# A change to a kernel

A Trainium2 kernel in raw Bass for eight cores. Each change is traced through the code before it is run; then its result is given, and at the end why.

## The inputs

From the reference program:

~~~python
kernel_name = 'mk_seq_preln_d1_jaxref_1024_bda8b1'
def setup_inputs(seed: int = 0):
    np.random.seed(seed)
    _w = jnp.asarray
    def _L0_attn_setup():
        import jax, jax.numpy as jnp
        import numpy as np
        N_HEADS = 1
        LATENT_DIM = 1024
        SCALE = 1.0 / float(np.sqrt(LATENT_DIM * N_HEADS))
        key = jax.random.key(seed)
        kx, kq, ko = jax.random.split(key, 3)
        B, S, D = (4, 4096, 1024)
        x = jax.random.normal(kx, (B, S, D), dtype=jnp.float32)
        w_qkv = jax.random.normal(kq, (3 * N_HEADS * (LATENT_DIM // N_HEADS), D), dtype=jnp.float32) * 0.02
        w_o = jax.random.normal(ko, (LATENT_DIM, N_HEADS * (LATENT_DIM // N_HEADS)), dtype=jnp.float32) * 0.02
        return {'x': x, 'w_qkv': w_qkv, 'w_o': w_o}
    _L0_attn_in = _L0_attn_setup()
    def _L0_ffn_setup():
        import jax, jax.numpy as jnp
        import numpy as np
        EPS = 1e-06
        LN_EPS = 1e-05
        def _absmean_core(W):
            gamma = jnp.mean(jnp.abs(W)) + EPS
            Ws = W / gamma
            Wq = jnp.sign(Ws) * jnp.minimum(jnp.round(jnp.abs(Ws)), 1.0)
            return (Wq, gamma)
        @jax.custom_vjp
        def absmean(W):
            return _absmean_core(W)[0]
        def _absmean_fwd(W):
            Wq, gamma = _absmean_core(W)
            return (Wq, gamma)
        def _absmean_bwd(gamma, g):
            return (g / gamma,)
        absmean.defvjp(_absmean_fwd, _absmean_bwd)
        def layernorm(x, w, b, eps=LN_EPS):
            mu = jnp.mean(x, axis=-1, keepdims=True)
            var = jnp.mean((x - mu) ** 2, axis=-1, keepdims=True)
            return (x - mu) * jax.lax.rsqrt(var + eps) * w + b
        key = jax.random.key(seed)
        k1, k2, k3 = jax.random.split(key, 3)
        d, h = (1024, 4096)
        B, T = (8, 2048)
        return {'x': jax.random.normal(k1, (B, T, d), jnp.float32), 'W_fc': jax.random.normal(k2, (h, d), jnp.float32), 'ln_w': jnp.ones((h,), jnp.float32), 'ln_b': jnp.zeros((h,), jnp.float32), 'W_proj': jax.random.normal(k3, (d, h), jnp.float32)}
    _L0_ffn_in = _L0_ffn_setup()
    _d = {
        "L0_attn_x": _L0_attn_in["x"],
        "L0_attn_w_qkv": _L0_attn_in["w_qkv"],
        "L0_attn_w_o": _L0_attn_in["w_o"],
        "L0_ffn_W_fc": _L0_ffn_in["W_fc"],
        "L0_ffn_ln_w": _L0_ffn_in["ln_w"],
        "L0_ffn_ln_b": _L0_ffn_in["ln_b"],
        "L0_ffn_W_proj": _L0_ffn_in["W_proj"],
    }
    _x0 = _d["L0_attn_x"]
    _d["L0_attn_x"] = jax.random.normal(jax.random.fold_in(jax.random.key(seed), 1), (16, 2048, 1024), dtype=_x0.dtype)
    del _x0
    return _d
~~~

## The kernel

This version passes the check below. Parts that the changes do not touch are left out, as marked.

~~~python
import numpy as np
import concourse.bass as bass
import concourse.mybir as mybir
from concourse.bass_utils import run_bass_kernel_spmd
from contextlib import ExitStack
F32 = mybir.dt.float32
I32 = mybir.dt.int32
BF16 = mybir.dt.bfloat16
F16 = mybir.dt.float16
F8 = mybir.dt.float8e4
AX = mybir.AxisListType.X
OP = mybir.AluOpType
AF = mybir.ActivationFunctionType
NCORES = 8
NT = 4096
D = 1024
H = 4096
NB = 8
NJ = 32
EPS = 1e-5
QEPS = 1e-6
INV_H = 1.0 / 4096.0
INV_W = 1.0 / float(D * H)
LSCALE = 1024.0
XO = list(range(4, 16)) + list(range(4))
SCAN0, SCAN1 = 1, 26
def scan_pairs(j):
    if not SCAN0 <= j < SCAN1:
        return []
    n = SCAN1 - SCAN0
    return list(range(16 * (j - SCAN0) // n, 16 * (j - SCAN0 + 1) // n))
J_GP = 27
J_QP = 29
N_QP0 = NJ - J_QP
LA = 4
K_V = (0, 8, 10, 12, 14)
K_ABS = 8
def build_nc():
    nc = bass.Bass("TRN2", target_bir_lowering=False)
    dx = nc.dram_tensor("x", [NT, D], F32, kind="ExternalInput").ap()
    dwv = nc.dram_tensor("wv", [D, D], F32, kind="ExternalInput").ap()
    dwo = nc.dram_tensor("wo", [D, D], F32, kind="ExternalInput").ap()
    dwf = nc.dram_tensor("wf", [16, 128, 2048], F32, kind="ExternalInput").ap()
    dwp = nc.dram_tensor("wp", [H, D], F32, kind="ExternalInput").ap()
    dlnw = nc.dram_tensor("lnw", [128, 32], F32, kind="ExternalInput").ap()
    dlnb = nc.dram_tensor("lnb", [128, 32], F32, kind="ExternalInput").ap()
    dident = nc.dram_tensor("ident", [128, 128], F32, kind="ExternalInput").ap()
    dout = nc.dram_tensor("out", [NT, D], F32, kind="ExternalOutput").ap()
    xg = dx.rearrange("(g p) d -> g p d", p=128)
    og = dout.rearrange("(g p) d -> g p d", p=128)
    wvg = dwv.rearrange("(c p) d -> c p d", p=128)
    wog = dwo.rearrange("(c p) d -> c p d", p=128)
    wpg = dwp.rearrange("(j p) d -> j p d", p=128)
    es = ExitStack()
    ps = lambda n, w: es.enter_context(nc.psum_tensor(n, [128, w], F32))
    sem = lambda n: es.enter_context(nc.semaphore(n))
    top = [(nc.sbuf_base + 31) // 32 * 32]
    def at(n, shape, dt, offset):
        return nc.alloc_sbuf_tensor_at(n, shape, dt, offset=offset)
    def new(n, shape, dt, nbytes):
        o = top[0]
        top[0] += (nbytes + 31) // 32 * 32
        return at(n, shape, dt, o)
    with es:
        big = top[0]
        top[0] += 131072
        WF = at("WF", [128, NJ, D], F32, big)
        WO1 = at("WO1", [128, 4, D], F32, big + 114688)
        G = at("G", [128, NJ, 2, 512], F16, big)
        QP = at("QP", [128, NJ, D], F8, big + 65536)
        hi32 = big + 98304
        U = at("U", [128, D], F32, hi32)
        AV = [at(f"AV{k}", [128, D], F32, hi32 + 4096 * (1 + k)) for k in range(2)]
        ATT1 = at("ATT1", [128, D], F32, hi32 + 12288)
        XE = [at(f"XE{k}", [128, D], F32, hi32 + 16384 + 4096 * k) for k in range(2)]
        HLm = [at(f"HL{k}", [128, 2, D], F16, hi32 + 24576 + 4096 * k) for k in range(2)]
        wv_at = top[0]
        QF = new("QF", [128, NJ, D], F8, 32768)
        WV = at("WV", [128, 8, D], F32, wv_at)
        lt_at = top[0]
        LT = new("LT", [128, 2, 8, 512], F16, 16384)
        WO0 = at("WO0", [128, 4, D], F32, lt_at)
        XRT = new("XR", [128, 4, D], F32, 16384)
        XR = [XRT[:, k, :] for k in range(4)]
        XR2 = [XRT[:, 2 * k:2 * k + 2, :].rearrange("p k d -> p (k d)") for k in range(2)]
        XS = [at(f"XS{n}", [128, D], F32, wv_at + 4096 * n) for n in range(8)]
        XS += [at(f"XS{8 + n}", [128, D], F32, lt_at + 4096 * n) for n in range(4)] + XR
        ATT0 = new("ATT0", [128, D], F32, 4096)
        s_at = top[0]
        S1 = new("S1", [128, 512], F32, 2048)
        S2 = new("S2", [128, 512], F32, 2048)
        gt_at = top[0]
        GT = [new(f"GT{k}", [128, 512], F32, 2048) for k in range(2)]
        i16_at = top[0]
        GSQ = new("GSQ", [128, 512], F32, 2048)
        split = at("split", [128, 32], F32, i16_at + 512)
        ident16 = at("ident16", [128, 128], F16, i16_at)
        HL0 = [at("HLa", [128, 2, D], F16, gt_at), at("HLb", [128, 2, D], F16, s_at)]
        HL = lambda gr: (HL0 if gr < 4 else HLm)[gr % 2]
        ATT = [ATT0, ATT1]
        lnw = new("lnw_c", [128, 32], F32, 128)
        lnb = new("lnb_c", [128, 32], F32, 128)
        LW = new("LW", [128, NJ, 6], BF16, 384)
        ident = new("ident_c", [128, 128], F32, 512)
        small = new("small", [128, 156], F32, 624)
        _c = [0]
        def cols(n):
            a = _c[0]
            _c[0] += n
            return small[:, a:a + n]
        one = cols(1); selu = cols(1); selv = cols(1)
        mx = cols(1); icc = cols(1); cc = cols(1)
        bnp = cols(24); mv1 = cols(8); mv2 = cols(8)
        ve = cols(4); rc1 = cols(4); r1 = cols(4); nb1 = cols(4)
        rc2 = cols(4); r2 = cols(4); nb2 = cols(4)
        vcol = cols(8); acol = cols(8); kcol = cols(1)
        pscan = cols(32)
        gsum = cols(1); tf = cols(1); tp = cols(1)
        m3 = cols(4); t3 = cols(4); rc3 = cols(4); r3 = cols(4); r3c = cols(4); nmr = cols(4)
        FB = ps("FB", 2048)
        PB = ps("PB", 2048)
        F = [FB[:, 512 * k:512 * k + 512] for k in range(4)]
        P = [PB[:, 1024 * k:1024 * k + 1024] for k in range(2)]
        d_cfg = sem("d_cfg")
        d_ring = [sem(f"d_ring{k}") for k in range(4)]
        d_x = [sem(f"d_x{k}") for k in range(12)]
        d_wv = [sem(f"d_wv{k}") for k in range(4)]
        d_wo = [sem(f"d_wo{k}") for k in range(4)]
        d_wf = [sem(f"d_wf{k}") for k in range(16)]
        d_tr = [sem(f"d_tr{k}") for k in range(2)]
        d_xe = [sem(f"d_xe{k}") for k in range(2)]
        d_out = [sem(f"d_out{k}") for k in range(2)]
        v_cfg = sem("v_cfg"); v_mx = sem("v_mx"); v_lw = sem("v_lw")
        v_rc1 = sem("v_rc1"); v_v = sem("v_v"); v_a = sem("v_a"); v_wa = sem("v_wa"); v_att = sem("v_att")
        v_rc2 = sem("v_rc2"); v_l = sem("v_l"); v_lo = sem("v_lo")
        v_gf = sem("v_gf"); v_tf = sem("v_tf"); v_qf = sem("v_qf")
        v_gp = sem("v_gp"); v_tp = sem("v_tp"); v_qp = sem("v_qp")
        v_hi = sem("v_hi"); v_s2 = sem("v_s2"); v_g = sem("v_g"); v_ev = sem("v_ev"); v_i16 = sem("v_i16")
        v_uv = sem("v_uv"); v_uvs = sem("v_uvs")
        v_rc3 = sem("v_rc3"); v_pf = sem("v_pf"); v_rest = sem("v_rest")
        v_rc4 = sem("v_rc4"); v_nb4 = sem("v_nb4"); v_acc = sem("v_acc")
        a_r1 = sem("a_r1"); a_r2 = sem("a_r2"); a_hi = sem("a_hi"); a_r3 = sem("a_r3")
        a_scf = sem("a_scf"); a_sf = sem("a_sf"); a_scp = sem("a_scp"); a_sp = sem("a_sp")
        a_gelu = sem("a_gelu"); a_sq = sem("a_sq")
        a_r4 = sem("a_r4"); a_l4 = sem("a_l4")
        a_ev = sem("a_ev")
        p_tr = sem("p_tr"); p_mx = sem("p_mx"); p_sv = sem("p_sv"); p_vb = sem("p_vb"); p_ab = sem("p_ab")
        p_gf = sem("p_gf"); p_gp = sem("p_gp"); p_fc = sem("p_fc"); p_proj = sem("p_proj")
        p_stat = sem("p_stat"); p_uv = sem("p_uv"); p_uvs = sem("p_uvs"); p_svb = sem("p_svb")
        ring = []
        for b in range(1, NB):
# ... lines 152 to 154 left out
            if b == 3:
                ring += [("wa", n) for n in range(16)]
        at_ring = {what: 68 + m for m, what in enumerate(ring)}
        def landed(r):
            return d_ring[r % 4], 16 * (r // 4 + 1)
        def released(m):
            what, n = ring[m]
            if what == "ln2":
                return v_lo, n + 1
            if what == "att":
                return v_acc, n + 1
            return v_wa, 16 + n + 1
        block = es.enter_context(nc.Block())
        @block.sync
        def _(sync):
            sync.dma_start(out=ident[:], in_=dident[:]).then_inc(d_cfg, 16)
            sync.dma_start(out=lnw[:], in_=dlnw[:]).then_inc(d_cfg, 16)
            sync.dma_start(out=lnb[:], in_=dlnb[:]).then_inc(d_cfg, 16)
            for n in range(16):
                if n < 12:
                    sync.dma_start(out=XS[n][:], in_=xg[XO[n], :, :]).then_inc(d_x[n], 16)
                else:
                    sync.dma_start(out=XS[n][:], in_=xg[XO[n], :, :]).then_inc(d_ring[n - 12], 16)
            for k in range(4):
# ... lines 179 to 181 left out
            for k in range(4):
                WO, h = (WO0, k) if k < 2 else (WO1, k - 2)
                if k < 2:
                    sync.wait_ge(p_sv, 2 * k + 10)
# ... lines 186 to 192 left out
            def transposes(gr):
                sync.wait_ge(v_lo, gr + 1)
                for s in range(2):
                    sync.dma_start_transpose(out=LT[:, s, :, 128 * (gr % 4):128 * (gr % 4) + 128],
                                             in_=HL(gr)[:, s, :]).then_inc(d_tr[gr % 2], 16)
            for t in range(32):
                if t < 4:
                    sync.wait_ge(v_lo, t + 1)
                else:
                    sync.wait_ge(a_scp, (t - 4) // 2 + 1)
                r = 4 + t
                sync.dma_start(out=XR[r % 4][:], in_=wpg[t, :, :]).then_inc(d_ring[r % 4], 16)
            for u in range(32):
                if u < 4:
                    sync.wait_ge(a_scp, 15 + u // 2)
                else:
                    sync.wait_ge(v_qp, u - 3)
# ... lines 210 to 259 left out
        def _(scalar):
            def sign_f(j, n=1):
                if j == 0:
                    scalar.wait_ge(v_tf, 1)
                scalar.activation(out=QF[:, j:j + n, :], in_=WF[:, j:j + n, :], func=AF.Sign, saturate=False,
                                  bias=tf).then_inc(a_sf, n)
            def sign_p(u):
                s, v = landed(36 + u)
                scalar.wait_ge(s, v)
                if u == 0:
                    scalar.wait_ge(v_tp, 1)
                scalar.activation(out=QP[:, u, :], in_=XR[(36 + u) % 4][:], func=AF.Sign, saturate=False,
                                  bias=tp).then_inc(a_sp, 1)
            def ln2(b):
                scalar.wait_ge(v_rc2, b + 1)
                scalar.activation(out=r2, in_=rc2, func=AF.Sqrt, scale=LSCALE * LSCALE).then_inc(a_r2, 1)
                for g in range(4):
                    gr = 4 * b + g
                    r = at_ring[("ln2", gr)]
                    scalar.wait_ge(v_l, gr + 1)
                    if gr >= 6:
                        scalar.wait_ge(d_tr[gr % 2], 32 * (gr // 2 - 2))
                    scalar.activation(out=HL(gr)[:, 0, :], in_=XR[r % 4][:], func=AF.Copy).then_inc(a_hi, 1)
            def stats(b):
                scalar.wait_ge(v_rc3, b + 1)
                scalar.activation(out=r3, in_=rc3, func=AF.Sqrt).then_inc(a_r3, 1)
            def abs_f(k):
                if k in K_V:
                    return
                n = k - sum(v < k for v in K_V)
                scalar.wait_ge(d_wf[k], 16)
                if n >= 1:
                    scalar.wait_ge(a_scf, n)
                if k < 15:
                    scalar.activation(out=PB[:].rearrange("p (j d) -> p j d", j=2), in_=WF[:, 2 * k:2 * k + 2, :],
                                      func=AF.Abs, accum_out=pscan[:, k:k + 1]).then_inc(a_scf, 1)
                else:
                    scalar.activation(out=P[0], in_=WF[:, 31, :], func=AF.Abs,
                                      accum_out=pscan[:, 16:17]).then_inc(a_scf, 1)
            def hi_0(g):
                scalar.wait_ge(v_l, g + 1)
                if g >= 2:
                    scalar.wait_ge(p_tr, 4 * (g - 2) + 4)
                scalar.activation(out=HL(g)[:, 0, :], in_=XR[g][:], func=AF.Copy).then_inc(a_hi, 1)
            def evict_hi(g):
                for h in range(2):
                    u = 4 * g + h
                    scalar.wait_ge(p_tr, u + 1)
                    scalar.activation(out=LT[:, 0, 4 * h:4 * h + 4, 128 * g:128 * g + 128],
                                      in_=F[u % 3].rearrange("p (c t) -> p c t", t=128),
                                      func=AF.Copy).then_inc(a_ev, 1)
            scalar.preload_act_table(AF.Sqrt)
            for q in range(8):
                k = 2 * (q % 2)
                scalar.wait_ge(v_rc1, q + 1)
                scalar.activation(out=r1[:, k:k + 2], in_=rc1[:, k:k + 2], func=AF.Sqrt).then_inc(a_r1, 1)
            for k in range(K_ABS):
                abs_f(k)
            scalar.wait_ge(v_rc2, 1)
            scalar.activation(out=r2, in_=rc2, func=AF.Sqrt, scale=LSCALE * LSCALE).then_inc(a_r2, 1)
            hi_0(0)
            hi_0(1)
            evict_hi(0)
            hi_0(2)
            evict_hi(1)
            hi_0(3)
            evict_hi(2)
            evict_hi(3)
            for k in range(K_ABS, 16):
                abs_f(k)
            scalar.preload_act_table(AF.Gelu)
            for j in range(LA):
                sign_f(j)
            for b in range(NB):
                for j in range(NJ):
                    c = NJ * b + j
                    if b == 0 and j % 2 == 0 and j + LA < NJ:
                        sign_f(j + LA, 2)
                    scalar.wait_ge(p_fc, c + 1)
                    if c >= 2:
                        scalar.wait_ge(v_g, c - 1)
                    scalar.activation(out=GT[c % 2][:], in_=F[j % 4], func=AF.Gelu,
                                      scale=1.0 / LSCALE).then_inc(a_gelu, 1)
                    if c >= 1:
                        scalar.wait_ge(v_s2, c)
                    scalar.wait_ge(a_gelu, c + 1)
                    scalar.activation(out=GSQ[:], in_=GT[c % 2][:], func=AF.Square).then_inc(a_sq, 1)
                    if b == 0:
                        for k in scan_pairs(j):
                            for t in (2 * k, 2 * k + 1):
                                s, v = landed(4 + t)
                                scalar.wait_ge(s, v)
                            if k >= 1:
                                scalar.wait_ge(a_scp, k)
                            scalar.activation(out=PB[:], in_=XR2[k % 2], func=AF.Abs,
                                              accum_out=pscan[:, k:k + 1]).then_inc(a_scp, 1)
                        if j >= J_QP:
                            if j == J_QP:
                                scalar.wait_ge(v_qf, 24)
                            sign_p(j - J_QP)
                if b == 0:
                    for u in range(N_QP0, NJ):
                        sign_p(u)
                scalar.preload_act_table(AF.Sqrt)
                if b == 0:
                    stats(0)
                    ln2(1)
                else:
                    if b + 1 < NB:
                        ln2(b + 1)
                    stats(b)
                if b == 1:
                    for q in range(4):
                        scalar.wait_ge(v_rc4, q + 1)
                        scalar.activation(out=r1, in_=rc1, func=AF.Sqrt).then_inc(a_r4, 1)
                        scalar.wait_ge(v_nb4, q + 1)
                        scalar.wait_ge(a_r4, q + 1)
                        for g in range(4):
                            r = at_ring[("att", 4 * q + g)]
                            scalar.activation(out=XR[r % 4][:], in_=XR[r % 4][:], func=AF.Identity,
                                              scale=r1[:, g:g + 1], bias=nb1[:, g:g + 1]).then_inc(a_l4, 1)
                if b + 1 < NB:
                    scalar.preload_act_table(AF.Gelu)
        @block.tensor
        def _(tensor):
            def spread(col, out, signal):
                last = None
                for c in range(8):
                    last = tensor.matmul(out=out[:, 128 * c:128 * c + 128],
                                         lhsT=col[:, c:c + 1].to_broadcast([128, 128]),
                                         rhs=ident[:], start=True, stop=True, skip_group_check=True)
                last.then_inc(signal, 1)
            def sums(b):
                last = None
                for q in range(4):
                    for k, S in enumerate((S1, S2)):
                        last = tensor.matmul(out=F[2][:, 2 * q + k:2 * q + k + 1],
                                             lhsT=S[:, 128 * q:128 * q + 128], rhs=one,
                                             start=True, stop=True, skip_group_check=True)
                last.then_inc(p_stat, 1)
            ones = one.to_broadcast([128, 128])
            tensor.wait_ge(d_cfg, 48)
            tensor.wait_ge(v_mx, 1)
# ... lines 403 to 420 left out
            for g in range(4):
                for sp in range(2):
                    for h in range(2):
                        u = 4 * g + 2 * sp + h
                        if h == 0 and sp == 0:
                            tensor.wait_ge(a_hi, g + 1)
                        if h == 0 and sp == 1:
                            tensor.wait_ge(v_lo, g + 1)
                        if u >= 3:
                            w = u - 3
                            if w // 2 % 2 == 0:
                                tensor.wait_ge(a_ev, 2 * (w // 4) + w % 2 + 1)
                            else:
                                tensor.wait_ge(v_ev, 2 * (w // 4) + w % 2 + 1)
                        last = None
                        for c in range(4):
                            d = 4 * h + c
# ... lines 438 to 441 left out
            tensor.wait_ge(v_gf, 1)
            tensor.matmul(out=F[3][:, 0:1], lhsT=ones, rhs=gsum, start=True, stop=True).then_inc(p_gf, 1)
            for b in range(NB):
                for j in range(NJ):
                    c = NJ * b + j
                    if j == 0:
                        if b == 0:
                            tensor.wait_ge(a_ev, 8)
                            tensor.wait_ge(v_ev, 8)
                        else:
                            for k in range(2):
                                tensor.wait_ge(d_tr[k], 64 * b)
                        if b == 1:
                            tensor.wait_ge(v_uvs, 1)
                            tensor.wait_ge(v_pf, 3)
                        if b == 3:
                            tensor.wait_ge(v_att, 2)
                    if j == 2 and b >= 1:
                        tensor.wait_ge(v_rc3, b)
                    if b == 0:
                        tensor.wait_ge(v_qf, j + 1)
                    if c >= 4:
                        tensor.wait_ge(a_gelu, c - 3)
                    last = None
                    for d in range(8):
                        for s in range(2):
                            last = tensor.matmul(out=F[j % 4], lhsT=QF[:, j, 128 * d:128 * d + 128],
                                                 rhs=LT[:, s, d, :],
                                                 start=(d == 0 and s == 0), stop=(d == 7 and s == 1))
                    last.then_inc(p_fc, 1)
                    if b == 0 and j == J_GP:
                        tensor.wait_ge(v_gp, 1)
                        tensor.matmul(out=PB[:, 2044:2045], lhsT=ones, rhs=gsum,
                                      start=True, stop=True).then_inc(p_gp, 1)
                if b == 0:
                    O = [P[0], P[1], FB[:, 0:1024]]
                    tensor.wait_ge(v_tp, 1)
                    for j in range(NJ):
                        tensor.wait_ge(v_g, j + 1)
                        tensor.wait_ge(v_qp, j + 1)
                        if j == 0:
                            tensor.wait_ge(a_gelu, NJ)
                        for tg in range(3):
                            last = None
                            for s in range(2):
                                for hh in range(2):
                                    last = tensor.matmul(out=O[tg][:, 512 * hh:512 * hh + 512],
                                                         lhsT=G[:, j, s, 128 * tg:128 * tg + 128],
                                                         rhs=QP[:, j, 512 * hh:512 * hh + 512],
                                                         start=(j == 0 and s == 0), stop=(j == 31 and s == 1),
                                                         skip_group_check=True)
                            if j == 31:
                                last.then_inc(p_proj, 1)
                        if j == 0:
                            tensor.wait_ge(v_s2, NJ)
                            sums(0)
                    tensor.wait_ge(v_rc3, 1)
                    last = None
                    for j in range(NJ):
                        for hh in range(2):
                            q = 32 * (j % 4)
                            last = tensor.matmul(out=F[2 + hh][q:q + 6, :], lhsT=LW[:, j, :],
                                                 rhs=QP[:, j, 512 * hh:512 * hh + 512],
                                                 start=(j < 4), stop=(j >= 28), skip_group_check=True,
                                                 tile_position=(0, q))
                    last.then_inc(p_uv, 1)
                    tensor.wait_ge(v_pf, 1)
                    for j in range(NJ):
                        last = None
                        for s in range(2):
                            for hh in range(2):
                                last = tensor.matmul(out=P[0][:, 512 * hh:512 * hh + 512],
                                                     lhsT=G[:, j, s, 384:512],
                                                     rhs=QP[:, j, 512 * hh:512 * hh + 512],
                                                     start=(j == 0 and s == 0), stop=(j == 31 and s == 1),
                                                     skip_group_check=True)
                        if j == 31:
                            last.then_inc(p_proj, 1)
                        if j in (3, 9):
                            k = 0 if j == 3 else 1
                            tensor.wait_ge(v_uv, k + 1)
                            sel = (selu, selv)[k]
                            last = None
                            for hh in range(2):
                                last = tensor.matmul(out=F[2 + hh], lhsT=sel.to_broadcast([128, 128]),
# ... lines 527 to 529 left out
                    continue
                for tg in range(4):
                    n = 4 * b + tg
                    tensor.wait_ge(v_pf, n if n == 4 else n - 1)
                    halves = [(0,), (1,)] if n == 31 else [(0, 1)]
                    for part in halves:
                        last = None
                        for j in range(NJ):
                            if tg == 0:
                                tensor.wait_ge(v_g, NJ * b + j + 1)
                            for s in range(2):
                                for hh in part:
                                    last = tensor.matmul(out=P[tg % 2][:, 512 * hh:512 * hh + 512],
                                                         lhsT=G[:, j, s, 128 * tg:128 * tg + 128],
                                                         rhs=QP[:, j, 512 * hh:512 * hh + 512],
                                                         start=(j == 0 and s == 0), stop=(j == 31 and s == 1),
                                                         skip_group_check=True)
                        last.then_inc(p_proj, 1)
                    if tg == 0:
                        tensor.wait_ge(a_gelu, NJ * (b + 1))
                        sums(b)
                        if b == 2:
                            tensor.wait_ge(v_acc, 16)
                            for hh in range(2):
                                last = tensor.matmul(out=F[hh], lhsT=ones, rhs=ATT1[:, 512 * hh:512 * hh + 512],
                                                     start=True, stop=True)
                            last.then_inc(p_svb, 1)
                    if b == 2 and tg == 1:
                        tensor.wait_ge(v_v, 2)
                        spread(vcol, FB[:, 0:1024], p_vb)
                    if b == 2 and tg == 2:
                        tensor.wait_ge(v_a, 2)
                        spread(acol, FB[:, 0:1024], p_ab)
        @block.vector
        def _(vector):
            def group_stats(tile, out):
                vector.bn_stats(out=bnp[:, 0:6], in_=tile[:, 0:512])
                vector.bn_stats(out=bnp[:, 6:12], in_=tile[:, 512:1024])
                vector.drain()
                vector.bn_aggr(out=out, in_=bnp[:, 0:12])
            def split3(src, dst):
                vector.tensor_copy(out=dst(0), in_=src)
                vector.drain()
                vector.tensor_tensor(out=split[:], in0=src, in1=dst(0), op=OP.subtract)
                vector.drain()
                vector.tensor_copy(out=dst(1), in_=split[:])
                vector.drain()
                vector.tensor_tensor(out=dst(2), in0=split[:], in1=dst(1), op=OP.subtract)
            def attend(tile, row, col, c):
                return vector.scalar_tensor_tensor(out=tile, in0=tile, scalar=1.0, in1=row,
                                                   op0=OP.mult, op1=OP.mult, accum_out=col[:, c:c + 1])
            def ln2_l(b):
# ... lines 582 to 598 left out
                for g in range(4):
                    gr = 4 * b + g
                    r = gr if b == 0 else at_ring[("ln2", gr)]
                    vector.tensor_scalar(out=XR[r % 4][:], in0=XR[r % 4][:], scalar1=r2[:, g:g + 1],
                                         scalar2=nb2[:, g:g + 1], op0=OP.mult, op1=OP.add).then_inc(v_l, 1)
            def ln2_lo(gr):
                r = gr if gr < 4 else at_ring[("ln2", gr)]
                vector.wait_ge(v_l, gr + 1)
                vector.wait_ge(a_hi, gr + 1)
                vector.tensor_tensor(out=HL(gr)[:, 1, :], in0=XR[r % 4][:], in1=HL(gr)[:, 0, :],
                                     op=OP.subtract).then_inc(v_lo, 1)
            def ln2(b):
                ln2_l(b)
                for g in range(4):
                    ln2_lo(4 * b + g)
            def evict_lo(g):
                for h in range(2):
                    u = 4 * g + 2 + h
                    vector.wait_ge(p_tr, u + 1)
                    vector.tensor_copy(out=LT[:, 1, 4 * h:4 * h + 4, 128 * g:128 * g + 128],
                                       in_=F[u % 3].rearrange("p (c t) -> p c t", t=128)).then_inc(v_ev, 1)
            def abs_f(k):
                vector.wait_ge(d_wf[k], 16)
                vector.tensor_reduce(out=pscan[:, k:k + 1], in_=WF[:, 2 * k:2 * k + 2, :].rearrange("p j d -> p (j d)"),
                                     axis=AX, op=OP.add, apply_absolute_value=True)
            def quant_f(j, n=1):
                vector.wait_ge(a_sf, j + n)
                vector.scalar_tensor_tensor(out=QF[:, j:j + n, :], in0=WF[:, j:j + n, :], scalar=tf,
                                            in1=QF[:, j:j + n, :], op0=OP.is_gt, op1=OP.min,
                                            saturate=False).then_inc(v_qf, n)
            def quant_p(u):
                vector.wait_ge(a_sp, u + 1)
                vector.scalar_tensor_tensor(out=QP[:, u, :], in0=XR[(36 + u) % 4][:], scalar=tp, in1=QP[:, u, :],
                                            op0=OP.is_gt, op1=OP.min, saturate=False).then_inc(v_qp, 1)
            def threshold(src, out):
                vector.tensor_scalar(out=out, in0=src, scalar1=INV_W, scalar2=QEPS, op0=OP.mult, op1=OP.add)
                vector.drain()
                return vector.tensor_scalar(out=out, in0=out, scalar1=0.5, scalar2=None, op0=OP.mult)
# ... lines 637 to 654 left out
            def first(gr, ps):
                xe = XE[gr % 2]
                vector.wait_ge(d_xe[gr % 2], 16 * (gr // 2 + 1))
                vector.wait_ge(p_proj, gr + 1)
                vector.scalar_tensor_tensor(out=xe[:], in0=ps, scalar=r3c[:, gr:gr + 1], in1=xe[:],
                                            op0=OP.mult, op1=OP.add).then_inc(v_pf, 1)
            def rest(gr):
                xe = XE[gr % 2]
                vector.drain()
                vector.scalar_tensor_tensor(out=xe[:], in0=U[:], scalar=nmr[:, gr:gr + 1], in1=xe[:],
                                            op0=OP.mult, op1=OP.add)
                vector.drain()
                vector.tensor_tensor(out=xe[:], in0=xe[:], in1=AV[0][:], op=OP.add).then_inc(v_rest, 1)
            def epilogue(gr):
                tg, b = gr % 4, gr // 4
# ... lines 670 to 677 left out
                if gr < 31:
                    vector.wait_ge(p_proj, gr + 1)
                    vector.scalar_tensor_tensor(out=xe[:], in0=ps, scalar=r3c[:, tg:tg + 1], in1=xe[:],
                                                op0=OP.mult, op1=OP.add).then_inc(v_pf, 1)
                else:
                    for hh in range(2):
                        c = slice(512 * hh, 512 * hh + 512)
                        vector.wait_ge(p_proj, 32 + hh)
                        vector.scalar_tensor_tensor(out=xe[:, c], in0=ps[:, c], scalar=r3c[:, tg:tg + 1],
                                                    in1=xe[:, c], op0=OP.mult, op1=OP.add).then_inc(v_pf, 1)
            def second_batch(q):
                for g in range(4):
# ... lines 690 to 701 left out
                for g in range(4):
# ... lines 703 to 707 left out
                    else:
                        vector.drain()
                        vector.tensor_tensor(out=ATT1[:], in0=ATT1[:], in1=tile[:], op=OP.add).then_inc(v_acc, 1)
            vector.memset(one, 1.0)
            vector.wait_ge(d_cfg, 48)
# ... lines 713 to 722 left out
            vector.drain()
            vector.tensor_scalar(out=icc.bitcast(I32), in0=icc.bitcast(I32), scalar1=0x7F800000, scalar2=None,
                                 op0=OP.bitwise_and)
            vector.drain()
            vector.reciprocal(out=cc, in_=icc)
            vector.drain()
            vector.tensor_scalar(out=cc, in0=cc, scalar1=16.0, scalar2=None, op0=OP.mult)
            vector.tensor_scalar(out=icc, in0=icc, scalar1=0.0625, scalar2=None, op0=OP.mult)
            vector.drain()
            vector.tensor_scalar(out=lnw[:], in0=lnw[:], scalar1=cc, scalar2=None, op0=OP.mult)
            vector.drain()
            split3(lnw[:], lambda s: LW[:, :, s])
            vector.drain()
            split3(lnb[:], lambda s: LW[:, :, 3 + s])
            vector.drain()
            for q in range(8):
                m = 2 * (q % 2)
                for i in range(2):
                    n = 2 * q + i
                    if n < 12:
                        vector.wait_ge(d_x[n], 16)
                    else:
                        vector.wait_ge(d_ring[n - 12], 16)
                    vector.bn_stats(out=bnp[:, 12 * i:12 * i + 6], in_=XS[n][:, 0:512])
# ... lines 747 to 753 left out
                var = mv1[:, 2 * m:2 * m + 4].rearrange("p (g k) -> p g k", k=2)[:, :, 1]
                vector.tensor_scalar(out=ve[:, m:m + 2], in0=var, scalar1=EPS, scalar2=None, op0=OP.add)
                vector.drain()
                vector.reciprocal(out=rc1[:, m:m + 2], in_=ve[:, m:m + 2]).then_inc(v_rc1, 1)
            vector.wait_ge(p_sv, 16)
            vector.tensor_copy(out=kcol, in_=F[2][:, 0:1])
            vector.drain()
            vector.tensor_scalar(out=ATT0[:], in0=FB[:, 0:1024], scalar1=kcol, scalar2=None, op0=OP.subtract)
            vector.drain()
            for c in range(8):
# ... lines 764 to 767 left out
            for c in range(8):
                vector.wait_ge(d_wo[c // 2], 16)
                attend((WO0 if c < 4 else WO1)[:, c % 4, :], FB[:, 0:1024], acol, c).then_inc(v_wa, 1)
            vector.drain().then_inc(v_a, 1)
            abs_f(0)
            vector.wait_ge(p_ab, 1)
            vector.tensor_copy(out=ATT0[:], in_=FB[:, 0:1024]).then_inc(v_att, 1)
            vector.drain()
            ln2_l(0)
            ln2_lo(0)
            ln2_lo(1)
            evict_lo(0)
            ln2_lo(2)
            evict_lo(1)
            ln2_lo(3)
            evict_lo(2)
            evict_lo(3)
            for k in K_V[1:]:
                abs_f(k)
            vector.wait_ge(d_wf[15], 16)
            vector.tensor_reduce(out=pscan[:, 15:16], in_=WF[:, 30, :], axis=AX, op=OP.add, apply_absolute_value=True)
            vector.wait_ge(a_scf, 16 - len(K_V))
            vector.drain()
            vector.reduce_sum(out=gsum, in_=pscan[:, 0:17], axis=AX).then_inc(v_gf, 1)
            vector.wait_ge(p_gf, 1)
            threshold(F[3][:, 0:1], tf).then_inc(v_tf, 1)
            for j in range(LA):
                quant_f(j)
            for b in range(NB):
                for j in range(NJ):
                    c = NJ * b + j
                    vector.wait_ge(a_gelu, c + 1)
                    g = GT[c % 2]
                    vector.tensor_scalar(out=G[:, j, 0, :], in0=g[:], scalar1=lnw[:, j:j + 1], scalar2=None,
                                         op0=OP.mult).then_inc(v_hi, 1)
                    if b == 0 and j % 2 == 0 and j + LA < NJ:
                        quant_f(j + LA, 2)
                    vector.wait_ge(a_sq, c + 1)
                    if j == 0:
                        if b >= 1:
                            vector.wait_ge(p_stat, b)
                        vector.tensor_copy(out=S1[:], in_=g[:])
                        vector.tensor_copy(out=S2[:], in_=GSQ[:]).then_inc(v_s2, 1)
                    else:
                        vector.tensor_tensor(out=S1[:], in0=S1[:], in1=g[:], op=OP.add)
                        vector.tensor_tensor(out=S2[:], in0=S2[:], in1=GSQ[:], op=OP.add).then_inc(v_s2, 1)
                    vector.wait_ge(v_hi, c + 1)
                    vector.scalar_tensor_tensor(out=G[:, j, 1, :], in0=g[:], scalar=lnw[:, j:j + 1],
                                                in1=G[:, j, 0, :], op0=OP.mult, op1=OP.subtract).then_inc(v_g, 1)
                    if b == 0:
                        if j == SCAN1 - 1:
                            vector.wait_ge(a_scp, 16)
                            vector.reduce_sum(out=gsum, in_=pscan[:, 0:16], axis=AX).then_inc(v_gp, 1)
                        if j == J_GP:
                            vector.wait_ge(p_gp, 1)
                            threshold(PB[:, 2044:2045], tp).then_inc(v_tp, 1)
                        if j >= J_QP:
                            quant_p(j - J_QP)
                if b == 0:
                    for u in range(N_QP0, NJ):
                        quant_p(u)
                    stats(0)
                    ln2(1)
                    first(0, P[0])
                    first(1, P[1])
                    vector.wait_ge(p_uv, 1)
                    vector.tensor_copy(out=AV[1][:], in_=FB[:, 1024:2048]).then_inc(v_uv, 1)
                    vector.wait_ge(p_uvs, 1)
                    vector.tensor_copy(out=U[:], in_=FB[:, 1024:2048]).then_inc(v_uv, 1)
                    vector.wait_ge(p_uvs, 2)
                    vector.tensor_copy(out=AV[1][:], in_=FB[:, 1024:2048]).then_inc(v_uvs, 1)
                    vector.drain()
                    vector.tensor_tensor(out=AV[0][:], in0=AV[1][:], in1=ATT0[:], op=OP.add)
                    rest(0)
                    rest(1)
                    first(2, FB[:, 0:1024])
                    rest(2)
                    epilogue(3)
                    continue
                if b + 1 < NB:
                    ln2(b + 1)
                stats(b)
                epilogue(4 * b)
# ... lines 851 to 874 left out
                if b == 2:
                    vector.wait_ge(p_ab, 2)
                    vector.tensor_copy(out=ATT1[:], in_=FB[:, 0:1024]).then_inc(v_att, 1)
                    vector.drain()
                    vector.tensor_tensor(out=AV[1][:], in0=AV[1][:], in1=ATT1[:], op=OP.add)
                    vector.drain()
                epilogue(4 * b + 3)
    return nc
_NC_CACHE = None
def kernel(L0_attn_x, L0_attn_w_qkv, L0_attn_w_o, L0_ffn_W_fc, L0_ffn_ln_w,
# ... lines 885 to 891 left out
    wp = np.ascontiguousarray(np.asarray(L0_ffn_W_proj, dtype=np.float32).T)
    lnw = np.ascontiguousarray(np.asarray(L0_ffn_ln_w, dtype=np.float32).reshape(32, 128).T)
    lnb = np.ascontiguousarray(np.asarray(L0_ffn_ln_b, dtype=np.float32).reshape(32, 128).T)
    ident = np.eye(128, dtype=np.float32)
    if _NC_CACHE is None:
        _NC_CACHE = build_nc()
# ... lines 898 to 909 left out
~~~

## The check

Each version is built for the chip and then run in the instruction-level simulator with its race detector on. The run must end, and the outputs must be finite and agree with the reference within bounds. A version can fail by a data race, a semaphore race, a deadlock, NaN or inf, wrong values, a read of memory that it has not written, or a refusal by the build. The simulator fills memory that was never written with NaN and refuses most reads of bytes that still belong to an earlier tile. The race detector takes semaphore waits and drains, with what follows from them, as order. Queue order serves between TensorE's matmuls and transposes, except in the row-tile case below; on another engine it does not order a compute instruction's write after an earlier compute instruction's read, whatever the distance. It also counts as data races, when nothing orders them, two engines on one PSUM bank and 32-partition quadrant, reads included; two matmuls from different row tiles of one tiling mode into one bank and quadrant; and two Pool instructions in which different Q7 cores both read or both write the same 16 partitions, the cores being counted from each operand's start partition. A wait on an engine's compute instruction covers its earlier compute instructions. Most reads of SBUF or PSUM bytes last written under another tensor's name are refused, padding included.

## Change 1, to the kernel above

~~~diff
--- before.py
+++ after.py
@@ -23,14 +23,9 @@
 INV_W = 1.0 / float(D * H)
 LSCALE = 1024.0
 XO = list(range(4, 16)) + list(range(4))
-SCAN0, SCAN1 = 1, 26
-def scan_pairs(j):
-    if not SCAN0 <= j < SCAN1:
-        return []
-    n = SCAN1 - SCAN0
-    return list(range(16 * (j - SCAN0) // n, 16 * (j - SCAN0 + 1) // n))
-J_GP = 27
-J_QP = 29
+SCAN_AT = (1, 3, 5, 7, 9, 11, 12, 13, 15, 17, 19, 20, 21, 23, 25, 27)
+J_GP = 28
+J_QP = 30
 N_QP0 = NJ - J_QP
 LA = 4
 K_V = (0, 8, 10, 12, 14)
@@ -90,9 +85,9 @@
         S1 = new("S1", [128, 512], F32, 2048)
         S2 = new("S2", [128, 512], F32, 2048)
         gt_at = top[0]
-        GT = [new(f"GT{k}", [128, 512], F32, 2048) for k in range(2)]
-        i16_at = top[0]
-        GSQ = new("GSQ", [128, 512], F32, 2048)
+        GTQ = new("GTQ", [128, 3, 512], F32, 6144)
+        GT = lambda c: GTQ[:, c % 3 if c < NJ else c % 2, :]
+        i16_at = gt_at + 4096
         split = at("split", [128, 32], F32, i16_at + 512)
         ident16 = at("ident16", [128, 128], F16, i16_at)
         HL0 = [at("HLa", [128, 2, D], F16, gt_at), at("HLb", [128, 2, D], F16, s_at)]
@@ -121,6 +116,7 @@
         PB = ps("PB", 2048)
         F = [FB[:, 512 * k:512 * k + 512] for k in range(4)]
         P = [PB[:, 1024 * k:1024 * k + 1024] for k in range(2)]
+        GSQ = lambda c: P[1][:, 512 * (c % 2):512 * (c % 2) + 512] if c < NJ else GTQ[:, 2, :]
         d_cfg = sem("d_cfg")
         d_ring = [sem(f"d_ring{k}") for k in range(4)]
         d_x = [sem(f"d_x{k}") for k in range(12)]
@@ -336,22 +332,24 @@
                     if b == 0 and j % 2 == 0 and j + LA < NJ:
                         sign_f(j + LA, 2)
                     scalar.wait_ge(p_fc, c + 1)
-                    if c >= 2:
+                    if b == 0 and c >= 3:
+                        scalar.wait_ge(v_g, c - 2)
+                    elif b >= 1:
                         scalar.wait_ge(v_g, c - 1)
-                    scalar.activation(out=GT[c % 2][:], in_=F[j % 4], func=AF.Gelu,
+                    scalar.activation(out=GT(c), in_=F[j % 4], func=AF.Gelu,
                                       scale=1.0 / LSCALE).then_inc(a_gelu, 1)
-                    if c >= 1:
+                    if b == 0 and c >= 2:
+                        scalar.wait_ge(v_s2, c - 1)
+                    elif b >= 1:
                         scalar.wait_ge(v_s2, c)
                     scalar.wait_ge(a_gelu, c + 1)
-                    scalar.activation(out=GSQ[:], in_=GT[c % 2][:], func=AF.Square).then_inc(a_sq, 1)
+                    scalar.activation(out=GSQ(c), in_=GT(c), func=AF.Square).then_inc(a_sq, 1)
                     if b == 0:
-                        for k in scan_pairs(j):
+                        for k in (i for i, at_j in enumerate(SCAN_AT) if at_j == j):
                             for t in (2 * k, 2 * k + 1):
                                 s, v = landed(4 + t)
                                 scalar.wait_ge(s, v)
-                            if k >= 1:
-                                scalar.wait_ge(a_scp, k)
-                            scalar.activation(out=PB[:], in_=XR2[k % 2], func=AF.Abs,
+                            scalar.activation(out=XR2[k % 2], in_=XR2[k % 2], func=AF.Abs,
                                               accum_out=pscan[:, k:k + 1]).then_inc(a_scp, 1)
                         if j >= J_QP:
                             if j == J_QP:
@@ -471,7 +469,7 @@
                     last.then_inc(p_fc, 1)
                     if b == 0 and j == J_GP:
                         tensor.wait_ge(v_gp, 1)
-                        tensor.matmul(out=PB[:, 2044:2045], lhsT=ones, rhs=gsum,
+                        tensor.matmul(out=PB[:, 0:1], lhsT=ones, rhs=gsum,
                                       start=True, stop=True).then_inc(p_gp, 1)
                 if b == 0:
                     O = [P[0], P[1], FB[:, 0:1024]]
@@ -481,7 +479,9 @@
                         tensor.wait_ge(v_qp, j + 1)
                         if j == 0:
                             tensor.wait_ge(a_gelu, NJ)
-                        for tg in range(3):
+                        for tg in (0, 2, 1) if j == 0 else range(3):
+                            if j == 0 and tg == 1:
+                                tensor.wait_ge(v_s2, NJ)
                             last = None
                             for s in range(2):
                                 for hh in range(2):
@@ -797,30 +797,32 @@
                 for j in range(NJ):
                     c = NJ * b + j
                     vector.wait_ge(a_gelu, c + 1)
-                    g = GT[c % 2]
-                    vector.tensor_scalar(out=G[:, j, 0, :], in0=g[:], scalar1=lnw[:, j:j + 1], scalar2=None,
+                    g = GT(c)
+                    vector.tensor_scalar(out=G[:, j, 0, :], in0=g, scalar1=lnw[:, j:j + 1], scalar2=None,
                                          op0=OP.mult).then_inc(v_hi, 1)
                     if b == 0 and j % 2 == 0 and j + LA < NJ:
                         quant_f(j + LA, 2)
                     vector.wait_ge(a_sq, c + 1)
+                    if j >= 1:
+                        vector.wait_ge(v_s2, c)
                     if j == 0:
                         if b >= 1:
                             vector.wait_ge(p_stat, b)
-                        vector.tensor_copy(out=S1[:], in_=g[:])
-                        vector.tensor_copy(out=S2[:], in_=GSQ[:]).then_inc(v_s2, 1)
+                        vector.tensor_copy(out=S1[:], in_=g)
+                        vector.tensor_copy(out=S2[:], in_=GSQ(c)).then_inc(v_s2, 1)
                     else:
-                        vector.tensor_tensor(out=S1[:], in0=S1[:], in1=g[:], op=OP.add)
-                        vector.tensor_tensor(out=S2[:], in0=S2[:], in1=GSQ[:], op=OP.add).then_inc(v_s2, 1)
+                        vector.tensor_tensor(out=S1[:], in0=S1[:], in1=g, op=OP.add)
+                        vector.tensor_tensor(out=S2[:], in0=S2[:], in1=GSQ(c), op=OP.add).then_inc(v_s2, 1)
                     vector.wait_ge(v_hi, c + 1)
-                    vector.scalar_tensor_tensor(out=G[:, j, 1, :], in0=g[:], scalar=lnw[:, j:j + 1],
+                    vector.scalar_tensor_tensor(out=G[:, j, 1, :], in0=g, scalar=lnw[:, j:j + 1],
                                                 in1=G[:, j, 0, :], op0=OP.mult, op1=OP.subtract).then_inc(v_g, 1)
                     if b == 0:
-                        if j == SCAN1 - 1:
+                        if j == SCAN_AT[-1]:
                             vector.wait_ge(a_scp, 16)
                             vector.reduce_sum(out=gsum, in_=pscan[:, 0:16], axis=AX).then_inc(v_gp, 1)
                         if j == J_GP:
                             vector.wait_ge(p_gp, 1)
-                            threshold(PB[:, 2044:2045], tp).then_inc(v_tp, 1)
+                            threshold(PB[:, 0:1], tp).then_inc(v_tp, 1)
                         if j >= J_QP:
                             quant_p(j - J_QP)
                 if b == 0:
~~~

### Trace

1. Hunks in order.
 - Constants: `SCAN_AT` (16 entries) replaces `scan_pairs`; `J_GP` becomes 28 and `J_QP` 30, so `N_QP0` is 2.
 - SBUF: `GTQ` [128,3,512], 6144 bytes, replaces two GT tiles and GSQ; `i16_at = gt_at + 4096`.
 - PSUM: `GSQ(c)` is in P[1] for c < 32 and in GTQ slot 2 afterwards.
 - Scalar: the Gelu and Square waits change in batch 0; the scan becomes an in-place Abs on `XR2[k % 2]`, and its `a_scp` wait goes.
 - Tensor: the threshold matmul moves to PB[:, 0:1]; at j == 0 the projection runs tg 0, 2, 1 with a `v_s2` wait before tg 1.
 - Vector: operands are renamed, a `v_s2` wait is added for j >= 1, and the `v_gp` and threshold sites move.

2. Space and aliases. Three 2048-byte tiles become one of 6144, so later offsets do not move. HLa's 4096 bytes cover slots 0 and 1; ident16 and split lie in slot 2, as under the old GSQ. Could GTQ overwrite ident16 while the transposes read it? Gelu waits `p_fc, c + 1`, and those matmuls follow the block-0 transposes on TensorE. Each slot is first written by Gelu as GTQ before any GTQ read: c = 0, 1, 2 fill slots 0, 1, 2. No read meets another tensor's name.

3. GT rotation in batch 0. Gelu c = 3 writes slot 0 after `v_g, c - 2` = 1, meaning chunk 0's low half is done. That vector instruction follows chunk 0's other reads of the slot, and vector had waited for `a_sq`, so scalar's own Square read is covered too. A middle trip, c = 16, writes slot 1, last used by c = 13, and waits v_g 14, which is c = 13's count. At c = 31, slot 1 was used by 28 and the wait is 29. The counts agree.

4. Crossing to batch 1. c = 29, 30, 31 hold slots 2, 0, 1.
 - Gelu 32 writes slot 0 with `v_g, c - 1` = 31: chunk 30 is done.
 - Square 32 writes slot 2, where chunk 29 finished at v_g 30.
 - Gelu 33 writes slot 1 with v_g 32: chunk 31 is done.
 - Square 33 waits v_s2 33, so the GSQ of c = 32 has been read.
 From there the old two-slot rule holds.

5. Squares in PSUM. FB fills banks 0 to 3 and PB banks 4 to 7, so GSQ(c) alternates banks 6 and 7. ScalarE may write PSUM in fp32. Vector's `in0=S2[:], in1=GSQ(c)` has one PSUM input, within the Trainium skill's PSUM page limit of one per VectorE instruction.
 Can scalar write a bank that vector is reading? Square c = 2 writes bank 6 after `v_s2, c - 1` = 1, so chunk 0's read is over. c = 31 writes bank 7 after v_s2 30, and chunk 29's read is count 30. Square c = 1 in bank 7 may overlap the read of bank 6: different banks, which that page says run clean.

6. First use of banks 6 and 7. Scalar's abs_f wrote all of PB earlier. Does anything order Square 0 after those writes? `sign_f(0)` waits `v_tf, 1`, and vector reaches that only after `a_scf, 16 - len(K_V)` = 11, covering every scalar abs_f. Ordered.

7. S1 and S2 accumulation. Scalar's Square now runs one chunk further ahead, so `a_sq` no longer implies that the previous sum has finished. Does S2 read a stale sum? The added `vector.wait_ge(v_s2, c)` for j >= 1 asks for c increments, those of chunks 0 to c-1. The S1 add precedes the S2 add on vector, so it is covered as well. At c = 32, j = 0 the new wait is skipped, but `a_sq, 33` follows scalar's `v_s2, 32`, and `p_stat, 1` orders TensorE's sums reads first. Closed.

8. In-place scan. `XR2[0]` is ring slots 0 and 1, `XR2[1]` slots 2 and 3; scan k waits for both loads. Its in and out are the same elements, both fp32 in SBUF. The next load into the pair, t = 2k + 4, waits `a_scp, (t - 4) // 2 + 1` = k + 1, after read and write alike. The quantization reload u = 0, 1 waits 15 (scan 14) and u = 2, 3 waits 16. The values destroyed are therefore reloaded before sign_p and quant_p. The removed `a_scp` wait had ordered successive PB writes, which no longer happen; scans k and k+2 are ordered through the DMA, and the pscan columns differ.

9. Scan count and threshold. SCAN_AT lists 16 positions from 1 to 27, one scan each, so a_scp reaches 16 at j = 27. Vector at j = 27 waits for 16 after its G work; scalar gets there with Gelu needing v_g 25 and Square needing v_s2 26, both earlier trips. TensorE at j = 28 signals p_fc 29, waits v_gp, then posts p_gp, and vector at j = 28 waits for that. Scalar's j = 29 needs p_fc 30, beyond v_gp but not beyond v_tp. No cycle forms.

10. Threshold location. PB[:, 0:1] is bank 4; scalar now uses banks 6 and 7 only. Bank 7, the old place, would have met the Squares. Vector reads bank 4 after p_gp, and the projection into P[0] waits v_tp, which follows the threshold's PSUM read across its drain. Ordered.

11. Quantization start. At j = 30 scalar waits v_qf 24, which frees WF rows 16 to 23 under QP, then sign_p(0) waits v_tp from vector's j = 28. Trips 30 and 31 do u = 0, 1 and the tail does 2 to 31 on both engines. No u is skipped or repeated.

12. Projection at j = 0. tg 0 writes banks 4 and 5; tg 2 writes banks 0 and 1 after a_gelu 32; tg 1 writes banks 6 and 7 only after `v_s2, NJ`. Could a Square or its read still be in flight there? v_s2 32 follows a_sq 32, so both are done. The `start` flag is per output and j == 0, so the order 0, 2, 1 leaves accumulation intact; at j == 31 the order is 0, 1, 2, matching the p_proj counts. v_s2 32 needs quant_p(0) on vector first, which needs sign_p(0) from scalar; neither needs the projection.

13. The left-out parts (stats, ln2_l, epilogue and others) cannot be judged; the printed uses of the renamed tiles are all converted.

14. Nothing fails on the printed lines. The riskiest new access is TensorE's first write of P[1], where Squares were written and read; `tensor.wait_ge(v_s2, NJ)` before tg 1 closes it. Next comes the S2 chain, closed by the added vector wait. The forecast is a pass.

Verdict before the run: it passes the check (chance of passing: 88 in 100).

### Result

The version passed the check. It also gave the right result on a Trainium2 chip.

## Why change 1 passed

A near version failed with a data race:

~~~text
PsumBankConflict: PSUM bank conflict (core 0): PE WRITE(PB) and the earlier Activation WRITE(PB) both use PSUM bank 5, partitions 0-31, and nothing orders them: the earlier instruction is Activation instruction #131 and engine PE is only synchronized with Activation instructions through #130.
Prior Instruction I-947 : ACT Activation out=[dt.float32@PB_set+512:[[2048, 128], [1, 512]]] in=[dt.float32@GTQ_75_set+512:[[1536, 128], [1, 512]], 0, 1, 0] func=ActivationFunctionType.Square  update:S[a_sq]++1
[cut]
~~~

From that version to this one:

~~~diff
--- before.py
+++ after.py
@@ -117,5 +117,5 @@
         F = [FB[:, 512 * k:512 * k + 512] for k in range(4)]
         P = [PB[:, 1024 * k:1024 * k + 1024] for k in range(2)]
-        GSQ = lambda c: PB[:, 512 * (c % 3):512 * (c % 3) + 512] if c < NJ else GTQ[:, 2, :]
+        GSQ = lambda c: P[1][:, 512 * (c % 2):512 * (c % 2) + 512] if c < NJ else GTQ[:, 2, :]
         d_cfg = sem("d_cfg")
         d_ring = [sem(f"d_ring{k}") for k in range(4)]
@@ -339,6 +339,6 @@
                     scalar.activation(out=GT(c), in_=F[j % 4], func=AF.Gelu,
                                       scale=1.0 / LSCALE).then_inc(a_gelu, 1)
-                    if b == 0 and c >= 3:
-                        scalar.wait_ge(v_s2, c - 2)
+                    if b == 0 and c >= 2:
+                        scalar.wait_ge(v_s2, c - 1)
                     elif b >= 1:
                         scalar.wait_ge(v_s2, c)
@@ -470,5 +470,5 @@
                     if b == 0 and j == J_GP:
                         tensor.wait_ge(v_gp, 1)
-                        tensor.matmul(out=PB[:, 2044:2045], lhsT=ones, rhs=gsum,
+                        tensor.matmul(out=PB[:, 0:1], lhsT=ones, rhs=gsum,
                                       start=True, stop=True).then_inc(p_gp, 1)
                 if b == 0:
@@ -480,5 +480,7 @@
                         if j == 0:
                             tensor.wait_ge(a_gelu, NJ)
-                        for tg in range(3):
+                        for tg in (0, 2, 1) if j == 0 else range(3):
+                            if j == 0 and tg == 1:
+                                tensor.wait_ge(v_s2, NJ)
                             last = None
                             for s in range(2):
@@ -821,5 +823,5 @@
                         if j == J_GP:
                             vector.wait_ge(p_gp, 1)
-                            threshold(PB[:, 2044:2045], tp).then_inc(v_tp, 1)
+                            threshold(PB[:, 0:1], tp).then_inc(v_tp, 1)
                         if j >= J_QP:
                             quant_p(j - J_QP)
~~~

The likeliest break was TensorE's first projection write into a bank whose last Square was still unordered. `tensor.wait_ge(a_gelu, NJ)` covers Gelu 31, but Square 31 comes next on the scalar queue and signals only `a_sq`.

The near version shows this. With `PB[:, 512 * (c % 3):...]`, 31 % 3 = 1 puts Square 31 at PB+512, bank 5, matching instruction #131, whose input is GTQ+512. The order 0, 1, 2 starts with tg 0 in P[0], banks 4 and 5. TensorE was synchronized only through #130, which fits Gelu 31. The message names only a PE write to PB; that it is tg 0's is likely.

Here the Squares use P[1], banks 6 and 7, so tg 0 (banks 4, 5) and tg 2 (banks 0, 1) avoid them. Before tg 1, `tensor.wait_ge(v_s2, NJ)` requires vector's 32nd S2 update, which follows `vector.wait_ge(a_sq, c + 1)` at 32. Square 31 and its read are then finished.

The rule comes from the message, and the Trainium skill's PSUM page agrees: accesses by two engines to one bank and quadrant need an order.

The trace in hindsight. The forecast was right, decided by step 12, repeated in step 14: `v_s2` at 32 implies `a_sq` at 32 before P[1] is written. One false phrase: step 10's "scalar now uses banks 6 and 7 only"; Gelu also reads `F[j % 4]`, banks 0 to 3. The threshold's bank 4 is still untouched by scalar there, so its conclusion stands. The other numbers recount: 16 scans, slots 2, 0, 1 for chunks 29 to 31, and waits of 25 and 26 at j = 27.

Step 2 leans on the partly left-out transpose lines, step 8 on the left-out reload DMAs, and step 13 names the unseen parts. The passes settle these doubts for the run on the simulator and, separately, for the result obtained on the chip.

To carry over. When scalar scratch moves into PSUM banks that a matmul later writes, check that TensorE waits on something that follows the last scratch write and its reader; a count raised by the preceding activation does not cover it.
